# A change to a kernel

A Trainium2 kernel in Tile for eight cores. Each change is traced through the code before it is run; then its result is given, and at the end why.

## The inputs

From the reference program:

~~~python
kernel_name = 'mk_prb_d1_jaxref_r8_14e9fd'
_drawn_inputs = setup_float32
def setup_float32(seed: int=0):
    np.random.seed(seed)
    _w = jnp.asarray
    def _L0_attn_setup():
        import jax, jax.numpy as jnp
        import numpy as np
        B, T = (4, 256)
        D_MODEL = 128
        N_HEADS = 8
        HEAD_DIM = 32
        KV_LRANK = 64
        def _orthogonalize_per_head(w):
            chunks = w.reshape(N_HEADS, HEAD_DIM, D_MODEL)
            def ns(m):
                A = m @ m.T
                Bm = 1.5 * jnp.eye(HEAD_DIM, dtype=m.dtype) - 0.5 * A
                return Bm @ m
            return jax.vmap(ns)(chunks).reshape(w.shape)
        key = jax.random.key(0)
        ks = jax.random.split(key, 6)
        def lin(k, out_dim, in_dim):
            bound = 1.0 / np.sqrt(in_dim)
            return jax.random.uniform(k, (out_dim, in_dim), jnp.float32, -bound, bound)
        Wq = _orthogonalize_per_head(lin(ks[0], N_HEADS * HEAD_DIM, D_MODEL))
        return {'x': jax.random.normal(ks[1], (B, T, D_MODEL), jnp.float32), 'Wq': Wq, 'Wkv_down': lin(ks[2], KV_LRANK, D_MODEL), 'Wk_up': lin(ks[3], N_HEADS * HEAD_DIM, KV_LRANK), 'Wv_up': lin(ks[4], N_HEADS * HEAD_DIM, KV_LRANK), 'Wo': lin(ks[5], D_MODEL, N_HEADS * HEAD_DIM)}
    _L0_attn_in = _L0_attn_setup()
    def _L0_ffn_setup():
        import jax, jax.numpy as jnp
        import numpy as np
        TOP_K = 2
        key = jax.random.key(0)
        ks = jax.random.split(key, 5)
        B, T, D, F, E = (2, 256, 128, 512, 8)
        x = jax.random.normal(ks[0], (B, T, D), dtype=jnp.float32)
        router_w = jax.random.normal(ks[1], (D, E + 1), dtype=jnp.float32) * 0.02
        router_b = jax.random.normal(ks[2], (E + 1,), dtype=jnp.float32) * 0.02
        w1 = jax.random.normal(ks[3], (E, D, F), dtype=jnp.float32) * 0.02
        w2 = jax.random.normal(ks[4], (E, F, D), dtype=jnp.float32) * 0.02
        return {'x': x, 'router_w': router_w, 'router_b': router_b, 'w1': w1, 'w2': w2}
    _L0_ffn_in = _L0_ffn_setup()
    _d = {'L0_attn_x': _L0_attn_in['x'], 'L0_attn_Wq': _L0_attn_in['Wq'], 'L0_attn_Wkv_down': _L0_attn_in['Wkv_down'], 'L0_attn_Wk_up': _L0_attn_in['Wk_up'], 'L0_attn_Wv_up': _L0_attn_in['Wv_up'], 'L0_attn_Wo': _L0_attn_in['Wo'], 'L0_ffn_router_w': _L0_ffn_in['router_w'], 'L0_ffn_router_b': _L0_ffn_in['router_b'], 'L0_ffn_w1': _L0_ffn_in['w1'], 'L0_ffn_w2': _L0_ffn_in['w2']}
    _x0 = _d['L0_attn_x']
    _d['L0_attn_x'] = jax.random.normal(jax.random.fold_in(jax.random.key(0), 1), (4, 1024, 128), dtype=_x0.dtype)
    del _x0
    return _d
def setup_float32(seed=0):
    import zlib
    import numpy as np
    out = dict(_drawn_inputs(seed))
    spreads = {}
    factors = {'L0_attn_Wq': 7.567,
     'L0_attn_Wkv_down': 7.632,
     'L0_attn_Wk_up': 7.562,
     'L0_attn_Wv_up': 6.046,
     'L0_attn_Wo': 6.062,
     'L0_ffn_router_b': 36.296,
     'L0_ffn_w1': 45.68,
     'L0_ffn_w2': 41.517,
     'L0_ffn_router_w': 8.0}
    for name, (base, spread) in spreads.items():
        noise = np.random.default_rng([zlib.crc32(name.encode()), seed]).standard_normal(out[name].shape)
        drawn = base * np.exp(spread * noise) if base else spread * noise
        out[name] = jnp.asarray(drawn.astype(out[name].dtype))
    for name, factor in factors.items():
        out[name] = (out[name] * factor).astype(out[name].dtype)
    return out
def setup_inputs():
    return {k: jnp.asarray(v).astype(jnp.bfloat16) for k, v in setup_float32(0).items()}
~~~

## The kernel

This version passes the check below.

~~~python
from concourse import mybir
import concourse.bass as bass
from concourse.masks import make_identity
dt = mybir.dt
AF = mybir.ActivationFunctionType
ALU = mybir.AluOpType
AX = mybir.AxisListType
F32, BF, FH = dt.float32, dt.bfloat16, dt.float16
SCALE = 32 ** -0.5
EULER = 2.718281828459045
def input_shard_spec():
    return {"L0_attn_x": (("core_a", "core_b"), None, None)}
def kernel(tc, ins, outs):
    nc = tc.nc
    out = outs[0]
    x = ins["L0_attn_x"]
    PE, ACT, DVE, POOL, SP = nc.tensor, nc.scalar, nc.vector, nc.gpsimd, nc.sync
    pid = nc.partition_id()
    half = pid % 2
    with tc.tile_pool(name="sb", bufs=1) as sb, \
         tc.tile_pool(name="pp", bufs=16) as pp, \
         tc.tile_pool(name="psE", bufs=2, space=bass.MemoryType.PSUM) as psE, \
         tc.tile_pool(name="psS", bufs=3, space=bass.MemoryType.PSUM) as psS, \
         tc.tile_pool(name="one", bufs=1, space=bass.MemoryType.PSUM) as one:
        def pE(shape, dtype, name):
            return psE.tile(shape, dtype, name=name, tag="E")
        def pS(shape, dtype, name):
            return psS.tile(shape, dtype, name=name, tag="S")
        xv = x[0].rearrange("(h p n) d -> h p n d", h=2, p=128, n=4)
        x_all = sb.tile([128, 8, 128], BF, name="x_all")
        SP.dma_start(out=x_all[:, 0:4, :], in_=xv[bass.ds(half, 1)].rearrange("h p n d -> p (h n) d"))
        wku_r = sb.tile([128, 2, 64], BF, name="wku_r")
        ACT.dma_start(out=wku_r[:], in_=ins["L0_attn_Wk_up"].rearrange("(j p) d -> p j d", p=128))
        wvu_r = sb.tile([128, 2, 64], BF, name="wvu_r")
        ACT.dma_start(out=wvu_r[:], in_=ins["L0_attn_Wv_up"].rearrange("(j p) d -> p j d", p=128))
        SP.dma_start(out=x_all[:, 4:8, :], in_=xv[bass.ds(1 - half, 1)].rearrange("h p n d -> p (h n) d"))
        wkd = sb.tile([64, 128], BF, name="wkd")
        SP.dma_start(out=wkd[:], in_=ins["L0_attn_Wkv_down"][:, :])
        wq_r = sb.tile([128, 2, 128], BF, name="wq_r")
        SP.dma_start(out=wq_r[:], in_=ins["L0_attn_Wq"].rearrange("(j p) d -> p j d", p=128))
        rw = sb.tile([128, 9], BF, name="rw")
        SP.dma_start(out=rw[:], in_=ins["L0_ffn_router_w"][:, :])
        rb = sb.tile([1, 9], BF, name="rb")
        SP.dma_start(out=rb[:], in_=ins["L0_ffn_router_b"].rearrange("(a e) -> a e", a=1))
        w1 = sb.tile([128, 8, 512], BF, name="w1")
        w1v = ins["L0_ffn_w1"].rearrange("e d f -> d e f")
        for e in range(0, 8, 2):
            SP.dma_start(out=w1[:, e:e + 2, :], in_=w1v[:, e:e + 2])
        wo_r = sb.tile([128, 256], BF, name="wo_r")
        SP.dma_start(out=wo_r[:], in_=ins["L0_attn_Wo"][:, :])
        w2 = sb.tile([128, 8, 4, 128], BF, name="w2")
        w2v = ins["L0_ffn_w2"].rearrange("e (p c) d -> p e c d", c=4)
        SP.dma_start(out=w2[:, 0:4], in_=w2v[:, 0:4])
        SP.dma_start(out=w2[:, 4:8], in_=w2v[:, 4:8])
        with tc.manual_schedule(engines={mybir.EngineType.PE, mybir.EngineType.Activation, mybir.EngineType.DVE, mybir.EngineType.Pool}):
            wz = sb.tile([128, 512], BF, name="wz")
            DVE.memset(wz[:], 0.0)
            idb = sb.tile([128, 128], BF, name="idb")
            make_identity(nc, idb[:])
            ACT.preload_act_table_set("natural_log_exp_and_others")
            epsb = sb.tile([128, 1], F32, name="epsb")
            DVE.memset(epsb[:], 1e-5)
            ones = sb.tile([128, 128], BF, name="ones")
            POOL.memset(ones[:], 1.0)
            wqT = sb.tile([128, 4, 128], FH, name="wqT")
            DVE.memset(wqT[:], 0.0)
            wkT = sb.tile([128, 4, 128], FH, name="wkT")
            DVE.memset(wkT[:], 0.0)
            idh = sb.tile([128, 128], FH, name="idh")
            POOL.tensor_copy(idh[:], idb[:])
            kb = sb.tile([128, 1], F32, name="kb")
            POOL.memset(kb[:], 0.0)
            POOL.memset(kb[32:33, :], 1.0)
            POOL.memset(kb[96:97, :], 1.0)
            iot = sb.tile([128, 9], F32, name="iot")
            POOL.iota(iot[:], [[1, 9]], base=0, channel_multiplier=0, allow_small_or_imprecise_dtypes=True)
            v = sb.tile([128, 8, 8, 33], FH, name="v")
            POOL.memset(v[:, :, :, 32:33], 1.0)
            nm = sb.tile([128, 4, 4, 128], FH, name="nm")
            tw = pE([128, 1024], F32, "tw")
            for i in range(9):
                PE.matmul(tw[:, 0:512], wz[:, 0:128], wz[:], start=True, stop=True)
            t1 = pS([64, 512], BF, "t1")
            for j in range(2):
                PE.transpose(t1[:, j * 128:(j + 1) * 128], wku_r[:, j, :], idb[:])
                PE.transpose(t1[:, 256 + j * 128:256 + (j + 1) * 128], wvu_r[:, j, :], idb[:])
            wkvT = sb.tile([64, 512], BF, name="wkvT")
            ACT.copy(wkvT[:], t1[:])
            st = sb.tile([128, 8, 6], F32, name="st")
            mv = sb.tile([128, 8, 2], F32, name="mv")
            rstd = sb.tile([128, 8], F32, name="rstd")
            lv = sb.tile([128, 8], F32, name="lv")
            nmr = sb.tile([128, 8], F32, name="nmr")
            xn = sb.tile([128, 8, 128], FH, name="xn")
            xnT = sb.tile([128, 1024], FH, name="xnT")
            xq = xnT[:, 0:512]
            def stats(g):
                for n in range(4 * g, 4 * g + 4):
                    DVE.bn_stats(st[:, n, :], x_all[:, n, :])
            def aggr(g):
                for n in range(4 * g, 4 * g + 4):
                    DVE.bn_aggr(mv[:, n, :], st[:, n, :])
            def root(g):
                s_ = slice(4 * g, 4 * g + 4)
                ACT.activation(lv[:, s_], mv[:, s_, 1], AF.Ln, bias=epsb[:])
                ACT.activation(rstd[:, s_], lv[:, s_], AF.Exp, scale=-0.5)
            def xn_dve(n):
                DVE.tensor_scalar(xn[:, n, :], x_all[:, n, :], mv[:, n, 0:1], rstd[:, n:n + 1], ALU.subtract, ALU.mult)
            def xn_act(n):
                ACT.activation(xn[:, n, :], x_all[:, n, :], AF.Identity, bias=nmr[:, n:n + 1], scale=rstd[:, n:n + 1])
            def mknmr(g):
                s_ = slice(4 * g, 4 * g + 4)
                DVE.scalar_tensor_tensor(nmr[:, s_], mv[:, s_, 0], -1.0, rstd[:, s_], ALU.mult, ALU.mult)
            def xpose(g):
                t3 = pS([128, 512], FH, "t3")
                for n in range(4):
                    PE.transpose(t3[:, n * 128:(n + 1) * 128], xn[:, g * 4 + n, :], idh[:])
                DVE.tensor_copy(xnT[:, g * 512:(g + 1) * 512], t3[:])
            stats(0)
            aggr(0)
            root(0)
            t4 = pS([128, 512], BF, "t4")
            for n in range(4):
                PE.transpose(t4[:, n * 128:(n + 1) * 128], x_all[:, n, :], idb[:])
            xrT = sb.tile([128, 512], BF, name="xrT")
            DVE.tensor_copy(xrT[:], t4[:])
            stats(1)
            t0 = pE([128, 256], BF, "t0")
            for j in range(2):
                PE.transpose(t0[:, j * 128:(j + 1) * 128], wq_r[:, j, :], idb[:])
            t2 = pS([128, 512], F32, "t2")
            PE.matmul(t2[:], wkd[:], wkvT[:], start=True, stop=True)
            t5 = pS([128, 6, 16], F32, "t5")
            for n in range(4):
                PE.matmul(t5[:, n, 0:9], xrT[:, n * 128:(n + 1) * 128], rw[:], start=True, stop=True)
            PE.matmul(t5[:, 4, 0:9], ones[:], rw[:], start=True, stop=True)
            PE.matmul(t5[:, 5, 0:9], ones[0:1, :], rb[:], start=True, stop=True)
            mknmr(0)
            xn_act(1)
            xn_dve(0)
            xn_dve(2)
            xn_dve(3)
            ACT.activation(wqT[:].rearrange("d p (h w) -> d p h w", h=2)[:, :, :, 0:32],
                           t0[:].rearrange("d (p h w) -> d p h w", p=4, h=2), AF.Copy, scale=SCALE)
            ACT.copy(wkT[:].rearrange("d p (h w) -> d p h w", h=2)[:, :, :, 0:32],
                     t2[:, 0:256].rearrange("d (p h w) -> d p h w", p=4, h=2))
            wvT = sb.tile([128, 256], FH, name="wvT")
            aggr(1)
            root(1)
            lg = sb.tile([128, 6, 9], F32, name="lg")
            DVE.tensor_copy(lg[:], t5[:, :, 0:9])
            xpose(0)
            qT, kT, qA, Pt, avt = {}, {}, {}, {}, {}
            hT = sb.tile([128, 8, 4, 512], BF, name="hT")
            mx = sb.tile([128, 4, 2, 4, 2], F32, name="mx")
            woT = sb.tile([64, 4, 128], FH, name="woT")
            G = sb.tile([128, 8, 512], BF, name="G")
            def proj_q(p):
                tq = pS([128, 512], F32, "tq")
                PE.matmul(tq[:], wqT[:, p, :], xq, start=True, stop=True)
                qT[p] = sb.tile([128, 512], FH, name=f"qT{p}")
                DVE.tensor_copy(qT[p][:], tq[:])
            def proj_k(p, c):
                if c == 0:
                    kT[p] = sb.tile([128, 1024], FH, name=f"kT{p}")
                tk = pS([128, 512], F32, "tk")
                PE.matmul(tk[:], wkT[:, p, :], xnT[:, c * 512:(c + 1) * 512], start=True, stop=True)
                ACT.activation(kT[p][:, c * 512:(c + 1) * 512], tk[:], AF.Identity, bias=kb[:])
            def proj_kk(p):
                kT[p] = sb.tile([128, 1024], FH, name=f"kT{p}")
                tk = pE([128, 1024], F32, "tk")
                for c in range(2):
                    PE.matmul(tk[:, c * 512:(c + 1) * 512], wkT[:, p, :], xnT[:, c * 512:(c + 1) * 512], start=True, stop=True)
                ACT.activation(kT[p][:], tk[:], AF.Identity, bias=kb[:])
            def proj_v(g):
                tv = pE([128, 4, 256], F32, "tv")
                for n in range(4):
                    PE.matmul(tv[:, n, :], xnT[:, (4 * g + n) * 128:(4 * g + n + 1) * 128], wvT[:], start=True, stop=True)
                ACT.copy(v[:, 4 * g:4 * g + 4, :, 0:32], tv[:].rearrange("k n (h w) -> k n h w", w=32))
            def ffn1(e, c2):
                th = pE([128, 2, 512], F32, "th")
                for i in range(2):
                    c = c2 * 2 + i
                    PE.matmul(th[:, i, :], w1[:, e, :].rearrange("d (p c) -> d c p", c=4)[:, c, :], xq, start=True, stop=True)
                ACT.activation(hT[:, e, 2 * c2:2 * c2 + 2, :], th[:], AF.Gelu)
            def smax(p, n, c):
                tS = [pS([128, 512], F32, "tS") for _ in range(2)]
                for h in range(2):
                    PE.matmul(tS[h][:], qT[p][64 * h:64 * h + 64, n * 128:(n + 1) * 128],
                              kT[p][64 * h:64 * h + 64, c * 512:(c + 1) * 512], start=True, stop=True)
                for h in range(2):
                    DVE.tensor_reduce(mx[:, p, c, n, h:h + 1], tS[h][:], AX.X, ALU.max, negate=True)
            def fin_max(p):
                DVE.tensor_tensor(nm[:, p].rearrange("q n (a b) -> q n a b", a=2)[:, :, :, 32], mx[:, p, 0], mx[:, p, 1], ALU.min)
                tm = pS([128, 512], F32, "tm")
                PE.matmul(tm[:], wqT[:, p, :], xq, start=True, stop=False, skip_group_check=True)
                for n in range(4):
                    PE.matmul(tm[:, n * 128:(n + 1) * 128], nm[:, p, n, :], idh[:], start=False, stop=True, skip_group_check=True)
                qA[p] = sb.tile([128, 512], FH, name=f"qA{p}")
                DVE.tensor_copy(qA[p][:], tm[:])
            acc = one.tile([128, 4, 128], F32, name="acc")
            first = [True]
            def acc_mm(n, lhsT, rhs, stop=False):
                PE.matmul(acc[:, n, :], lhsT, rhs, start=first[0], stop=stop, skip_group_check=True)
                first[0] = False
            def expu(p, kt):
                tE = pE([128, 2, 512], F32, "tE")
                for h in range(2):
                    PE.matmul(tE[:, h, :], kT[p][64 * h:64 * h + 64, kt * 128:(kt + 1) * 128],
                              qA[p][64 * h:64 * h + 64, :], start=True, stop=True)
                P = pp.tile([128, 2, 512], BF, name="P")
                ACT.activation(P[:], tE[:], AF.Exp)
                Pt[p, kt] = P
            def avmm(p, kt):
                if kt == 0:
                    avt[p] = pS([128, 4, 2, 33], F32, "av")
                P = Pt[p, kt]
                for n in range(4):
                    for h in range(2):
                        PE.matmul(avt[p][:, n, h, :], P[:, h, n * 128:(n + 1) * 128], v[:, kt, 2 * p + h, :],
                                  start=(kt == 0 and n == 0 and h == 0), stop=(kt == 7), skip_group_check=True)
            at_ = {}
            def norm1(p):
                a = avt[p]
                R = sb.tile([128, 4, 2], F32, name=f"R{p}")
                DVE.reciprocal(R[:], a[:, :, :, 32])
                at = sb.tile([128, 4, 2, 32], FH, name=f"at{p}")
                DVE.tensor_tensor(at[:], a[:, :, :, 0:32], R[:].unsqueeze(3).to_broadcast([128, 4, 2, 32]), ALU.mult)
                at_[p] = at
            def norm2(p):
                tt = pS([64, 512], FH, "tt")
                for n in range(4):
                    PE.transpose(tt[:, n * 128:(n + 1) * 128], at_[p][:, n].rearrange("q h w -> q (h w)"), idh[:])
                aT = sb.tile([64, 512], FH, name=f"aT{p}")
                DVE.tensor_copy(aT[:], tt[:])
                at_[p] = aT
            def norm3(p):
                for n in range(4):
                    acc_mm(n, at_[p][:, n * 128:(n + 1) * 128], woT[:, p, :], stop=(p == 3))
            def ffn2(i):
                e, c = divmod(i, 4)
                for n in range(4):
                    acc_mm(n, hT[:, e, c, n * 128:(n + 1) * 128], w2[:, e, c, :])
            proj_k(0, 0)
            proj_q(0)
            b49 = [128, 4, 9]
            T49 = lambda nm_: sb.tile(b49, F32, name=nm_)
            lo, l1, l2, l3, u, ex, g1, g2, g = [T49(q) for q in ("lo", "l1", "l2", "l3", "u", "ex", "g1", "g2", "g")]
            POOL.tensor_tensor(l1[:], lg[:, 4:5, :].to_broadcast(b49), mv[:, 0:4, 0:1].to_broadcast(b49), ALU.mult)
            POOL.tensor_tensor(l2[:], lg[:, 0:4, :], l1[:], ALU.subtract)
            POOL.tensor_tensor(l3[:], l2[:], rstd[:, 0:4].unsqueeze(2).to_broadcast(b49), ALU.mult)
            POOL.tensor_tensor(lo[:], l3[:], lg[:, 5:6, :].to_broadcast(b49), ALU.add)
            m8 = sb.tile([128, 4, 8], F32, name="m8")
            i8 = sb.tile([128, 4, 8], dt.uint32, name="i8")
            i8f = sb.tile([128, 4, 2], F32, name="i8f")
            zs = sb.tile([128, 4], F32, name="zs")
            for n in range(4):
                DVE.max(m8[:, n, :], lo[:, n, :])
            POOL.tensor_tensor(u[:], lo[:], m8[:, :, 0:1].to_broadcast(b49), ALU.subtract)
            ACT.activation(ex[:], u[:], AF.Exp)
            ACT.preload_act_table(AF.Gelu)
            for n in range(4):
                DVE.max_index(i8[:, n, :], m8[:, n, :], lo[:, n, :])
            xn_dve(4)
            xn_dve(5)
            xn_dve(6)
            xn_dve(7)
            smax(0, 0, 0)
            xpose(1)
            proj_k(0, 1)
            ffn1(0, 0)
            DVE.tensor_copy(i8f[:], i8[:, :, 0:2])
            ib = iot[:].unsqueeze(1).to_broadcast(b49)
            DVE.tensor_reduce(zs[:], ex[:], AX.X, ALU.add)
            DVE.tensor_tensor(g1[:], ib, i8f[:, :, 0:1].to_broadcast(b49), ALU.is_equal)
            DVE.tensor_tensor(g2[:], ib, i8f[:, :, 1:2].to_broadcast(b49), ALU.is_equal)
            DVE.reciprocal(zs[:], zs[:])
            POOL.tensor_tensor(g1[:], g1[:], g2[:], ALU.add)
            POOL.tensor_tensor(g1[:], ex[:], g1[:], ALU.mult)
            POOL.tensor_tensor(g[:], g1[:], zs[:].unsqueeze(2).to_broadcast(b49), ALU.mult)
            gb = sb.tile([128, 4, 8], BF, name="gb")
            POOL.tensor_copy(gb[:], g[:, :, 0:8])
            POOL.memset(nm[:, 0], 0.0)
            POOL.memset(nm[:, 1:4], 0.0)
            smax(0, 1, 0)
            ACT.copy(wvT[:], t2[:, 256:512])
            def gates():
                t6 = pS([8, 512], BF, "t6")
                for n in range(4):
                    PE.transpose(t6[:, n * 128:(n + 1) * 128], gb[:, n, :], idb[:])
                gT = sb.tile([8, 512], BF, name="gT")
                DVE.tensor_copy(gT[:], t6[:])
                gdram = nc.dram_tensor("gdram", [8, 512], BF)
                SP.dma_start(out=gdram[:, :], in_=gT[:])
                SP.dma_start(out=G[:], in_=gdram[:, :].flatten().rearrange("(a n) -> a n", a=1).to_broadcast([128, 4096]).rearrange("p (e t) -> p e t", e=8))
            def wout():
                t7 = pS([64, 512], BF, "t7")
                for p in range(4):
                    PE.transpose(t7[:, p * 128:(p + 1) * 128], wo_r[:, 64 * p:64 * p + 64], idb[:])
                DVE.tensor_copy(woT[:].rearrange("a p d -> a (p d)"), t7[:])
            alane = [("g", e, c2) for e in range(8) for c2 in range(2)][1:] + [("x", p, kt) for p in range(4) for kt in range(8)]
            alane.insert(2, ("k", 1))
            alane.insert(7, ("k", 2))
            alane.insert(10, ("v", 0))
            alane.insert(12, ("v", 1))
            alane.insert(16, ("k", 3))
            dlane = [(0, n, 0) for n in range(2, 4)] + [(0, n, 1) for n in range(4)]
            for p in range(1, 4):
                dlane += [(p, n, c) for n in range(4) for c in range(2)]
            tA, tD = 0.0, 0.0
            ai, di = 0, 0
            gated = set()
            av_todo = []
            f2 = 0
            gq = []
            gates_done = False
            def flush_gates():
                while gq and gates_done:
                    e = gq.pop(0)
                    for c2 in range(2):
                        POOL.tensor_tensor(hT[:, e, 2 * c2:2 * c2 + 2, :], hT[:, e, 2 * c2:2 * c2 + 2, :],
                                           G[:, e, :].unsqueeze(1).to_broadcast([128, 2, 512]), ALU.mult)
            sdone = {0: 2, 1: 0, 2: 0, 3: 0}
            fin = {}
            def filler():
                nonlocal f2, tD
                if av_todo:
                    av_todo.pop(0)()
            while ai < len(alane) or di < len(dlane):
                flush_gates()
                can_a = ai < len(alane)
                if can_a and alane[ai][0] == "x" and alane[ai][1] not in fin:
                    can_a = False
                if can_a and alane[ai][0] == "x":
                    tA = max(tA, fin[alane[ai][1]] + 1.0)
                if can_a and (tA <= tD or di >= len(dlane)):
                    it = alane[ai]
                    ai += 1
                    if it[0] == "g":
                        ffn1(it[1], it[2])
                        tA += 0.93
                        if it[2] == 1:
                            gq.append(it[1])
                    elif it[0] == "k":
                        proj_kk(it[1])
                        tA += 1.0
                    elif it[0] == "v":
                        proj_v(it[1])
                        tA += 0.95
                    else:
                        _, p, kt = it
                        expu(p, kt)
                        tA += 0.93
                        if p == 3:
                            if kt > 0:
                                avmm(p, kt - 1)
                        elif kt == 7:
                            av_todo += [lambda p=p, i=i: (avmm(p, 2 * i), avmm(p, 2 * i + 1)) for i in range(4)]
                            av_todo += [lambda p=p: norm1(p), lambda p=p: norm2(p), lambda p=p: norm3(p)]
                        if f2 < 32 and (p > 0 or kt > 3):
                            ffn2(f2)
                            f2 += 1
                        filler()
                else:
                    p, n, c = dlane[di]
                    if p not in qT:
                        proj_q(p)
                        tD += 0.6
                    smax(p, n, c)
                    tD += 1.2
                    di += 1
                    sdone[p] += 1
                    if sdone[p] == 8:
                        fin_max(p)
                        tD += 0.8
                        fin[p] = tD
                    if di == 1:
                        gates()
                        gates_done = True
                        tD += 0.4
                    if di == 6:
                        wout()
                        tD += 0.4
                    filler()
            while av_todo:
                filler()
            while f2 < 32:
                ffn2(f2)
                f2 += 1
            avmm(3, 7)
            norm1(3)
            norm2(3)
            norm3(3)
            base = sb.tile([128, 4, 128], F32, name="base")
            POOL.tensor_tensor(base[:], xn[:, 0:4], g[:, :, 8:9].to_broadcast([128, 4, 128]), ALU.mult)
            POOL.tensor_tensor(base[:], base[:], x_all[:, 0:4], ALU.add)
            res = sb.tile([128, 4, 128], BF, name="res")
            DVE.tensor_tensor(res[:], acc[:], base[:], ALU.add)
        every = sb.tile([128, 8, 512], BF, name="every")
        with tc.collective(replica_groups=[list(range(8))], shared_outs=[every[:]], sems=1) as cc:
            (recv,) = cc.sems
            cc.remote_dma_broadcast_einops(every[:], res[:].rearrange("p n d -> p (n d)"), remote_sem=recv, repeat="R p f -> S p R f")
            cc.wait_inc(recv, 16, acquire=[every[:]])
        SP.dma_start(out=out.rearrange("b (h p n) d -> p (b h) (n d)", h=2, p=128, n=4), in_=every[:])
~~~

## The check

Each version is built for the chip and then run in the instruction-level simulator with its race detector on. The run must end, and the outputs must be finite and agree with the reference within bounds. A version can fail by a data race, a semaphore race, a deadlock, NaN or inf, wrong values, a read of memory that it has not written, or a refusal by the build. The simulator fills memory that was never written with NaN and refuses most reads of bytes that still belong to an earlier tile. Tile gives a tile its slot at its first write; tiles of one tag take their slots in the order in which the code first writes them, while other ready work may be reordered; a deadlock over slots is found when the kernel is built. The race detector takes semaphore waits and drains, with what follows from them, as order. Queue order serves between TensorE's matmuls and transposes, except in the row-tile case below; on another engine it does not order a compute instruction's write after an earlier compute instruction's read, whatever the distance. It also counts as data races, when nothing orders them, two engines on one PSUM bank and 32-partition quadrant, reads included; two matmuls from different row tiles of one tiling mode into one bank and quadrant; and two Pool instructions in which different Q7 cores both read or both write the same 16 partitions, the cores being counted from each operand's start partition. A wait on an engine's compute instruction covers its earlier compute instructions. Most reads of SBUF or PSUM bytes last written under another tensor's name are refused, padding included.

## Change 1, to the kernel above

~~~diff
--- before.py
+++ after.py
@@ -33,11 +33,11 @@
         ACT.dma_start(out=wku_r[:], in_=ins["L0_attn_Wk_up"].rearrange("(j p) d -> p j d", p=128))
         wvu_r = sb.tile([128, 2, 64], BF, name="wvu_r")
         ACT.dma_start(out=wvu_r[:], in_=ins["L0_attn_Wv_up"].rearrange("(j p) d -> p j d", p=128))
+        wkd = sb.tile([64, 128], BF, name="wkd")
+        ACT.dma_start(out=wkd[:], in_=ins["L0_attn_Wkv_down"][:, :])
+        wq_r = sb.tile([128, 2, 128], BF, name="wq_r")
+        ACT.dma_start(out=wq_r[:], in_=ins["L0_attn_Wq"].rearrange("(j p) d -> p j d", p=128))
         SP.dma_start(out=x_all[:, 4:8, :], in_=xv[bass.ds(1 - half, 1)].rearrange("h p n d -> p (h n) d"))
-        wkd = sb.tile([64, 128], BF, name="wkd")
-        SP.dma_start(out=wkd[:], in_=ins["L0_attn_Wkv_down"][:, :])
-        wq_r = sb.tile([128, 2, 128], BF, name="wq_r")
-        SP.dma_start(out=wq_r[:], in_=ins["L0_attn_Wq"].rearrange("(j p) d -> p j d", p=128))
         rw = sb.tile([128, 9], BF, name="rw")
         SP.dma_start(out=rw[:], in_=ins["L0_ffn_router_w"][:, :])
         rb = sb.tile([1, 9], BF, name="rb")
@@ -78,8 +78,10 @@
             POOL.memset(v[:, :, :, 32:33], 1.0)
             nm = sb.tile([128, 4, 4, 128], FH, name="nm")
             tw = pE([128, 1024], F32, "tw")
-            for i in range(9):
-                PE.matmul(tw[:, 0:512], wz[:, 0:128], wz[:], start=True, stop=True)
+            def warm(k):
+                for _ in range(k):
+                    PE.matmul(tw[:, 0:512], wz[:, 0:128], wz[:], start=True, stop=True)
+            warm(5)
             t1 = pS([64, 512], BF, "t1")
             for j in range(2):
                 PE.transpose(t1[:, j * 128:(j + 1) * 128], wku_r[:, j, :], idb[:])
@@ -118,38 +120,38 @@
                 DVE.tensor_copy(xnT[:, g * 512:(g + 1) * 512], t3[:])
             stats(0)
             aggr(0)
-            root(0)
+            warm(1)
             t4 = pS([128, 512], BF, "t4")
             for n in range(4):
                 PE.transpose(t4[:, n * 128:(n + 1) * 128], x_all[:, n, :], idb[:])
             xrT = sb.tile([128, 512], BF, name="xrT")
-            DVE.tensor_copy(xrT[:], t4[:])
-            stats(1)
+            ACT.copy(xrT[:], t4[:])
+            root(0)
+            ACT.preload_act_table(AF.Gelu)
+            t2 = pS([128, 512], F32, "t2")
+            PE.matmul(t2[:], wkd[:], wkvT[:], start=True, stop=True)
             t0 = pE([128, 256], BF, "t0")
             for j in range(2):
                 PE.transpose(t0[:, j * 128:(j + 1) * 128], wq_r[:, j, :], idb[:])
-            t2 = pS([128, 512], F32, "t2")
-            PE.matmul(t2[:], wkd[:], wkvT[:], start=True, stop=True)
             t5 = pS([128, 6, 16], F32, "t5")
             for n in range(4):
                 PE.matmul(t5[:, n, 0:9], xrT[:, n * 128:(n + 1) * 128], rw[:], start=True, stop=True)
             PE.matmul(t5[:, 4, 0:9], ones[:], rw[:], start=True, stop=True)
             PE.matmul(t5[:, 5, 0:9], ones[0:1, :], rb[:], start=True, stop=True)
-            mknmr(0)
-            xn_act(1)
-            xn_dve(0)
-            xn_dve(2)
-            xn_dve(3)
-            ACT.activation(wqT[:].rearrange("d p (h w) -> d p h w", h=2)[:, :, :, 0:32],
-                           t0[:].rearrange("d (p h w) -> d p h w", p=4, h=2), AF.Copy, scale=SCALE)
-            ACT.copy(wkT[:].rearrange("d p (h w) -> d p h w", h=2)[:, :, :, 0:32],
-                     t2[:, 0:256].rearrange("d (p h w) -> d p h w", p=4, h=2))
+            warm(3)
+            DVE.tensor_scalar(wqT[:].rearrange("d p (h w) -> d p h w", h=2)[:, :, :, 0:32],
+                              t0[:].rearrange("d (p h w) -> d p h w", p=4, h=2), SCALE, None, ALU.mult)
+            DVE.tensor_copy(wkT[:].rearrange("d p (h w) -> d p h w", h=2)[:, :, :, 0:32],
+                            t2[:, 0:256].rearrange("d (p h w) -> d p h w", p=4, h=2))
             wvT = sb.tile([128, 256], FH, name="wvT")
-            aggr(1)
-            root(1)
             lg = sb.tile([128, 6, 9], F32, name="lg")
+            for n in range(4):
+                xn_dve(n)
             DVE.tensor_copy(lg[:], t5[:, :, 0:9])
+            DVE.bn_stats(st[:, 4, :], x_all[:, 4, :])
             xpose(0)
+            for n in range(5, 8):
+                DVE.bn_stats(st[:, n, :], x_all[:, n, :])
             qT, kT, qA, Pt, avt = {}, {}, {}, {}, {}
             hT = sb.tile([128, 8, 4, 512], BF, name="hT")
             mx = sb.tile([128, 4, 2, 4, 2], F32, name="mx")
@@ -158,6 +160,9 @@
             def proj_q(p):
                 tq = pS([128, 512], F32, "tq")
                 PE.matmul(tq[:], wqT[:, p, :], xq, start=True, stop=True)
+                qT[p] = tq
+            def evac_q(p):
+                tq = qT[p]
                 qT[p] = sb.tile([128, 512], FH, name=f"qT{p}")
                 DVE.tensor_copy(qT[p][:], tq[:])
             def proj_k(p, c):
@@ -192,6 +197,7 @@
                     DVE.tensor_reduce(mx[:, p, c, n, h:h + 1], tS[h][:], AX.X, ALU.max, negate=True)
             def fin_max(p):
                 DVE.tensor_tensor(nm[:, p].rearrange("q n (a b) -> q n a b", a=2)[:, :, :, 32], mx[:, p, 0], mx[:, p, 1], ALU.min)
+            def fin_q(p):
                 tm = pS([128, 512], F32, "tm")
                 PE.matmul(tm[:], wqT[:, p, :], xq, start=True, stop=False, skip_group_check=True)
                 for n in range(4):
@@ -243,38 +249,45 @@
                     acc_mm(n, hT[:, e, c, n * 128:(n + 1) * 128], w2[:, e, c, :])
             proj_k(0, 0)
             proj_q(0)
+            evac_q(0)
+            ACT.copy(wvT[:], t2[:, 256:512])
             b49 = [128, 4, 9]
             T49 = lambda nm_: sb.tile(b49, F32, name=nm_)
-            lo, l1, l2, l3, u, ex, g1, g2, g = [T49(q) for q in ("lo", "l1", "l2", "l3", "u", "ex", "g1", "g2", "g")]
+            lo, l1, l2, l3, u, ex, g1, g2, g, th_, den, num = [
+                T49(q) for q in ("lo", "l1", "l2", "l3", "u", "ex", "g1", "g2", "g", "th_", "den", "num")]
             POOL.tensor_tensor(l1[:], lg[:, 4:5, :].to_broadcast(b49), mv[:, 0:4, 0:1].to_broadcast(b49), ALU.mult)
             POOL.tensor_tensor(l2[:], lg[:, 0:4, :], l1[:], ALU.subtract)
             POOL.tensor_tensor(l3[:], l2[:], rstd[:, 0:4].unsqueeze(2).to_broadcast(b49), ALU.mult)
             POOL.tensor_tensor(lo[:], l3[:], lg[:, 5:6, :].to_broadcast(b49), ALU.add)
+            aggr(1)
+            POOL.tensor_scalar(rstd[:, 4:8], mv[:, 4:8, 1], 1e-5, -0.5, ALU.add, ALU.pow)
             m8 = sb.tile([128, 4, 8], F32, name="m8")
             i8 = sb.tile([128, 4, 8], dt.uint32, name="i8")
             i8f = sb.tile([128, 4, 2], F32, name="i8f")
             zs = sb.tile([128, 4], F32, name="zs")
             for n in range(4):
                 DVE.max(m8[:, n, :], lo[:, n, :])
+            smax(0, 0, 0)
+            ffn1(0, 0)
             POOL.tensor_tensor(u[:], lo[:], m8[:, :, 0:1].to_broadcast(b49), ALU.subtract)
-            ACT.activation(ex[:], u[:], AF.Exp)
-            ACT.preload_act_table(AF.Gelu)
+            ACT.activation(th_[:], u[:], AF.Tanh, scale=0.5)
+            POOL.tensor_scalar(den[:], th_[:], -1.0, 1.0, ALU.mult, ALU.add)
+            POOL.tensor_scalar(num[:], th_[:], 1.0, None, ALU.add)
+            for n in range(4, 8):
+                xn_dve(n)
+            smax(0, 1, 0)
+            xpose(1)
+            DVE.reciprocal(den[:], den[:])
+            POOL.tensor_tensor(ex[:], num[:], den[:], ALU.mult)
             for n in range(4):
                 DVE.max_index(i8[:, n, :], m8[:, n, :], lo[:, n, :])
-            xn_dve(4)
-            xn_dve(5)
-            xn_dve(6)
-            xn_dve(7)
-            smax(0, 0, 0)
-            xpose(1)
-            proj_k(0, 1)
-            ffn1(0, 0)
             DVE.tensor_copy(i8f[:], i8[:, :, 0:2])
             ib = iot[:].unsqueeze(1).to_broadcast(b49)
-            DVE.tensor_reduce(zs[:], ex[:], AX.X, ALU.add)
             DVE.tensor_tensor(g1[:], ib, i8f[:, :, 0:1].to_broadcast(b49), ALU.is_equal)
             DVE.tensor_tensor(g2[:], ib, i8f[:, :, 1:2].to_broadcast(b49), ALU.is_equal)
+            DVE.tensor_reduce(zs[:], ex[:], AX.X, ALU.add)
             DVE.reciprocal(zs[:], zs[:])
+            proj_k(0, 1)
             POOL.tensor_tensor(g1[:], g1[:], g2[:], ALU.add)
             POOL.tensor_tensor(g1[:], ex[:], g1[:], ALU.mult)
             POOL.tensor_tensor(g[:], g1[:], zs[:].unsqueeze(2).to_broadcast(b49), ALU.mult)
@@ -282,8 +295,8 @@
             POOL.tensor_copy(gb[:], g[:, :, 0:8])
             POOL.memset(nm[:, 0], 0.0)
             POOL.memset(nm[:, 1:4], 0.0)
-            smax(0, 1, 0)
-            ACT.copy(wvT[:], t2[:, 256:512])
+            ffn1(0, 1)
+            smax(0, 2, 0)
             def gates():
                 t6 = pS([8, 512], BF, "t6")
                 for n in range(4):
@@ -292,38 +305,51 @@
                 DVE.tensor_copy(gT[:], t6[:])
                 gdram = nc.dram_tensor("gdram", [8, 512], BF)
                 SP.dma_start(out=gdram[:, :], in_=gT[:])
-                SP.dma_start(out=G[:], in_=gdram[:, :].flatten().rearrange("(a n) -> a n", a=1).to_broadcast([128, 4096]).rearrange("p (e t) -> p e t", e=8))
+                for e in range(0, 8, 2):
+                    SP.dma_start(out=G[:, e:e + 2, :], in_=gdram[e:e + 2, :].flatten().rearrange("(a n) -> a n", a=1).to_broadcast([128, 1024]).rearrange("p (e t) -> p e t", e=2))
             def wout():
                 t7 = pS([64, 512], BF, "t7")
                 for p in range(4):
                     PE.transpose(t7[:, p * 128:(p + 1) * 128], wo_r[:, 64 * p:64 * p + 64], idb[:])
                 DVE.tensor_copy(woT[:].rearrange("a p d -> a (p d)"), t7[:])
-            alane = [("g", e, c2) for e in range(8) for c2 in range(2)][1:] + [("x", p, kt) for p in range(4) for kt in range(8)]
+            alane = [("g", e, c2) for e in range(8) for c2 in range(2)][2:] + [("x", p, kt) for p in range(4) for kt in range(8)]
             alane.insert(2, ("k", 1))
             alane.insert(7, ("k", 2))
             alane.insert(10, ("v", 0))
             alane.insert(12, ("v", 1))
             alane.insert(16, ("k", 3))
-            dlane = [(0, n, 0) for n in range(2, 4)] + [(0, n, 1) for n in range(4)]
+            dlane = [("s", 0, 3, 0)] + [("s", 0, n, 1) for n in range(4)]
             for p in range(1, 4):
-                dlane += [(p, n, c) for n in range(4) for c in range(2)]
+                dlane += [("s", p, n, c) for n in range(4) for c in range(2)]
+            for p in range(4):
+                i = max(j for j, d in enumerate(dlane) if d[:2] == ("s", p))
+                dlane.insert(i + 1, ("fa", p))
+                dlane.insert(min(i + 3, len(dlane)), ("fb", p))
+                if p < 3:
+                    dlane.insert(i - 1, ("q", p + 1))
+                    dlane.insert(i + 1, ("qe", p + 1))
+            dlane.insert(1, ("gates",))
+            dlane.insert(7, ("wout",))
             tA, tD = 0.0, 0.0
             ai, di = 0, 0
-            gated = set()
             av_todo = []
             f2 = 0
+            fin = {}
             gq = []
+            tP = 8.0
+            gdone = {}
             gates_done = False
+            projected = {0}
             def flush_gates():
+                nonlocal tP
                 while gq and gates_done:
-                    e = gq.pop(0)
+                    e, t = gq.pop(0)
                     for c2 in range(2):
                         POOL.tensor_tensor(hT[:, e, 2 * c2:2 * c2 + 2, :], hT[:, e, 2 * c2:2 * c2 + 2, :],
                                            G[:, e, :].unsqueeze(1).to_broadcast([128, 2, 512]), ALU.mult)
-            sdone = {0: 2, 1: 0, 2: 0, 3: 0}
-            fin = {}
+                    tP = max(tP, t) + 4.3
+                    gdone[e] = tP + 1.0
             def filler():
-                nonlocal f2, tD
                 if av_todo:
                     av_todo.pop(0)()
             while ai < len(alane) or di < len(dlane):
@@ -331,24 +357,30 @@
                 can_a = ai < len(alane)
                 if can_a and alane[ai][0] == "x" and alane[ai][1] not in fin:
                     can_a = False
+                can_d = di < len(dlane)
+                if can_d and dlane[di][0] == "s" and dlane[di][1] not in projected:
+                    can_d = False
                 if can_a and alane[ai][0] == "x":
-                    tA = max(tA, fin[alane[ai][1]] + 1.0)
-                if can_a and (tA <= tD or di >= len(dlane)):
+                    tA = max(tA, fin[alane[ai][1]] + 0.5)
+                if can_a and (tA <= tD or not can_d):
                     it = alane[ai]
                     ai += 1
                     if it[0] == "g":
                         ffn1(it[1], it[2])
                         tA += 0.93
                         if it[2] == 1:
-                            gq.append(it[1])
+                            gq.append((it[1], tA))
                     elif it[0] == "k":
                         proj_kk(it[1])
+                        projected.add(it[1])
                         tA += 1.0
                     elif it[0] == "v":
                         proj_v(it[1])
                         tA += 0.95
                     else:
                         _, p, kt = it
+                        if p == 0 and kt == 0:
+                            tA += 1.3
                         expu(p, kt)
                         tA += 0.93
                         if p == 3:
@@ -357,31 +389,38 @@
                         elif kt == 7:
                             av_todo += [lambda p=p, i=i: (avmm(p, 2 * i), avmm(p, 2 * i + 1)) for i in range(4)]
                             av_todo += [lambda p=p: norm1(p), lambda p=p: norm2(p), lambda p=p: norm3(p)]
-                        if f2 < 32 and (p > 0 or kt > 3):
-                            ffn2(f2)
-                            f2 += 1
+                        for _ in range(2):
+                            if f2 < 32 and gdone.get(f2 // 4, 1e9) < tA:
+                                ffn2(f2)
+                                f2 += 1
                         filler()
                 else:
-                    p, n, c = dlane[di]
-                    if p not in qT:
-                        proj_q(p)
+                    it = dlane[di]
+                    di += 1
+                    if it[0] == "s":
+                        smax(*it[1:])
+                        tD += 1.2
+                        filler()
+                    elif it[0] == "q":
+                        proj_q(it[1])
+                    elif it[0] == "qe":
+                        evac_q(it[1])
                         tD += 0.6
-                    smax(p, n, c)
-                    tD += 1.2
-                    di += 1
-                    sdone[p] += 1
-                    if sdone[p] == 8:
-                        fin_max(p)
-                        tD += 0.8
-                        fin[p] = tD
-                    if di == 1:
+                    elif it[0] == "fa":
+                        fin_max(it[1])
+                        tD += 0.1
+                    elif it[0] == "fb":
+                        fin_q(it[1])
+                        tD += 0.6
+                        fin[it[1]] = tD
+                    elif it[0] == "gates":
                         gates()
                         gates_done = True
+                        gq.insert(0, (0, 0.0))
                         tD += 0.4
-                    if di == 6:
+                    else:
                         wout()
                         tD += 0.4
-                    filler()
             while av_todo:
                 filler()
             while f2 < 32:
~~~

### Trace

1. Hunks, in order.
 - DMA: `wkd` and `wq_r` loads move from SP to ACT.
 - `warm(k)` replaces nine matmuls into `tw` (tag E), as 5+1+3.
 - xrT copy goes to ACT; `root(0)` follows; Gelu preload is early; t2 is now before t0; `wqT`/`wkT` evacuations go to DVE; all `xn` on DVE; stats(1) is split.
 - `proj_q` is split into `proj_q`/`evac_q` (tag S held between); `fin_max` into `fin_max`/`fin_q`.
 - Router: tanh form of exp, new tiles `th_`, `den`, `num`; `rstd[:,4:8]` by POOL pow; `smax`, `ffn1` moved.
 - `G` loaded by four DMAs; `dlane` holds typed entries; `gdone` gates `ffn2`.

2. Loads. Same tiles, same bytes, and all readers come later through tile dependencies. ACT is an HWDGE issuer, and the Trainium skill's DMA page lists it beside SP. Closed.

3. `tw`. Tag E has 2 slots of 2 banks: `tw` slot 0, `t0` slot 1. `warm(3)` writes `tw` after `t0` is written; only PE touches `tw`, and DVE reads `t0` in other banks. `th` of `ffn1(0,0)` needs one slot: `tw`'s last writer is earlier on PE, `t0` is freed by the `wqT` tensor_scalar. PSUM total: 4 + 3 + 1 = 8 banks, unchanged.

4. Tag S (3 slots), first trips. t1 a, t4 b, t2 c. t5 takes a after `ACT.copy(wkvT)`. t3 takes b after `ACT.copy(xrT)`. tk takes a after the `lg` copy; tq takes b after the `xnT` copy. The tS pair takes slots freed by `kT` (ACT), `evac_q` or `ACT.copy(wvT[:], t2[:, 256:512])`. Each release is emitted before the pair and depends on nothing later.

5. Does the new engine order close a cycle? DVE: four `max`, reduce of smax(0,0,0), xn 4..7, reduce of smax(0,1,0), `xnT` copy, `reciprocal(den)`. POOL: lo, rstd, u, den, num, ex. `max` needs lo; lo needs `lg`. `xn_dve(4)` needs POOL rstd, which needs `aggr(1)`, earlier on DVE. `den` needs ACT tanh, behind the Gelu of `ffn1(0,0)`, whose matmuls follow only smax(0,0,0) on PE. `ex` needs the reciprocal; DVE reaches it once `xpose(1)` is done on PE, and that needs only xn 4..7 and a slot from the reduces. No edge points back.

6. First reads. `mv[:,4:8]` is written by `aggr(1)` from st 4..7: `bn_stats` for 4 before `xpose(0)`, and `range(5, 8)` after. `rstd[:,0:4]` is written by root(0), `[:,4:8]` by POOL before `xn_dve(4)`. `nmr` is now never written, and `mknmr`, its only writer, and `xn_act`, its reader, are never called; it is never read, so there is no stale read. Both `wqT` and `wkT` are zeroed before the partial writes.

7. Values. th = tanh(u/2), so (1+th)/(1-th) = e^u. At u = 0, 1/1 = 1; for very negative u, num goes to about 0 and den to 2. u never exceeds 0, so den stays in [1,2]: no division by zero. (var + 1e-5)^-0.5 equals the old Ln/Exp form. `ALU.pow` on POOL in fp32: the Trainium skill does not say whether the engine takes it; operands are SBUF only, so the PSUM rule is met. New Pool operands all start at partition 0, so cores match.

8. New DVE operands. `tensor_scalar(wqT.., t0.., SCALE, None, ALU.mult)` has one PSUM input and an fp16 SBUF output with partition plus three free dims; `norm1`'s tensor_tensor already has as many. The PSUM page allows bf16 reads. The `t2` bank is read by DVE then ACT; Tile serializes two engines on one bank within a tensor.

9. dlane by hand. Start: s(0,3,0), four s(0,n,1), eight each for p = 1..3 (29). p = 0: i = 4; fa at 5, fb at 7, q1 at 3, qe1 at 5. After gates at 1 and wout at 7: s030, gates, s001, s011, q1, s021, qe1, wout, s031, fa0, s100, fb0, s101... smax counts for p = 0: three before the loop plus five gives 8 of `mx`. p = 1: q2, s130, qe2, s131, fa1, s200, fb1. p = 3: fa3, and fb3 by min(i+3, len) at the end. Every qe precedes its first s.

10. Can `av` + `tq` + two tS overrun three slots? Yes in count: at q3..qe3, `av` of p = 0 may be held. tS0 takes the third slot; the tS1 matmul waits on PE. The reduce of tS0 is next on DVE and needs only tS0's matmul, so it runs and frees the slot for tS1. `evac_q` and `norm1` come after. No cycle. Reuse of one bank by row tiles 0 and 64 is ordered through that reduce. Two `av` at once happen only for p = 3, when `dlane` is exhausted (fin[3] needed) and no tq is live; `tt` uses the third slot.

11. Does the loop get stuck or index past the end? alane: 14 g, with k1 at 2, k2 at 7, v at 10 and 12, k3 at 16, all before the x entries at 19 onward. When `can_d` is false because p is not projected, alane is still at g/k/v, so `can_a` is true. When x is blocked by `fin`, every p is projected and dlane advances. Once di is at the end, `fin` is complete. Closed.

12. Gating. `ffn1(0,0)` and `ffn1(0,1)` are emitted before the loop; `gq.insert(0, (0, 0.0))` comes with gates, and e = 1..7 when c2 == 1. `gdone[e]` is set only after the POOL multiplies are emitted, so `ffn2` reads gated hT. The tail `while f2 < 32` finishes the rest, and the last flush happens before x entries end. The first `acc_mm`, whichever it is, carries start; the other columns then find clear bits and overwrite.

13. `G` chunks: gdram[e:e+2] is 1024 elements, to `[128, 2, 512]`; four chunks cover 8 experts. The write-then-read order on `gdram` is the same tensor dependency, with overlapping rows.

14. Pool `pp`: at most p's 8 plus the next 8 tiles; `av_todo` pops a pair per x, so slots free with emitted releases. `woT` is emitted before fin[0], `v` before any x.

15. Forecast. No race, cycle or unwritten read follows from the printed lines. The riskiest access is the held `tq` beside `av` and a tS pair; it is closed by `DVE.tensor_reduce(... tS[h][:] ...)`, which frees tS0 on its own. What is left is whether the builder takes POOL `pow`, on which nothing printed decides. A pass is expected.

Verdict before the run: it passes the check (chance of passing: 79 in 100).

### Result

The version was refused by the build.

~~~text
AssertionError: tensor_scalar on nc.gpsimd: op0=add and op1=pow must each be one of bypass, add, subtract, mult, max, min, is_equal, is_gt, is_ge, is_le, is_lt, the Pool engine's TENSOR_SCALAR op set (neuron-cc: NCC_IXCG966 "Instruction engine check failed (Pool)"; a bit-vector op pair is a Vector-engine-only form there, NCC_IBIR766). not_equal and the bit-vector ops run on nc.vector.tensor_scalar; divide, pow, mod and abs_max on neither engine's tensor_scalar
~~~

## Trying a fix

Steps 7 and 15 left open whether Pool takes `pow`. The message's op0=add, op1=pow are those of `POOL.tensor_scalar(rstd[:, 4:8], ...)`, and it bars `pow` on DVE too. `root(1)` supplies the value; moving the Gelu preload behind it keeps both roots on the first table set.

~~~diff
--- before.py
+++ after.py
@@ -128,5 +128,4 @@
             ACT.copy(xrT[:], t4[:])
             root(0)
-            ACT.preload_act_table(AF.Gelu)
             t2 = pS([128, 512], F32, "t2")
             PE.matmul(t2[:], wkd[:], wkvT[:], start=True, stop=True)
@@ -261,5 +260,6 @@
             POOL.tensor_tensor(lo[:], l3[:], lg[:, 5:6, :].to_broadcast(b49), ALU.add)
             aggr(1)
-            POOL.tensor_scalar(rstd[:, 4:8], mv[:, 4:8, 1], 1e-5, -0.5, ALU.add, ALU.pow)
+            root(1)
+            ACT.preload_act_table(AF.Gelu)
             m8 = sb.tile([128, 4, 8], F32, name="m8")
             i8 = sb.tile([128, 4, 8], dt.uint32, name="i8")
~~~

`root(1)` reads `mv[:, 4:8, 1]` after `aggr(1)` and writes `rstd[:, 4:8]` before `xn_dve(4)`, using the Ln and Exp form that passed before. On ACT it waits only for DVE work that needs no later ACT result, so no cycle arises, and it takes no PSUM slot. The other Pool `tensor_scalar` calls use only add and mult. The remaining risk is a fault elsewhere in the large reordering that the build's refusal hid. Chance of passing: 83 in 100.

The patched version passed the check.

The pass confirms that the `pow` pair was the fault that stopped the build, and that the reordered router, `dlane` and held `tq` hold in the simulator; the patched version was not run on a chip. The patch cures the fault but gives up the second root on Pool and the Gelu preload before `t2`. No run tested `root(1)` without the preload's move; it may have been enough, since `expu` already runs Exp after Gelu without a preload.

## Why change 1 failed

An ALU op is legal only in the instruction forms whose op set on that engine contains it. The rule comes from the build's message, and shapes, memory and ordering play no part. Before the change, `root(1)` formed the same power on ACT as a Ln followed by an Exp with `scale=-0.5`, so no ALU op had to express it.

On a chip. The build refuses this version, so no program exists and nothing reaches a chip.

The trace in hindsight. Step 7 went wrong. It raised the question of `ALU.pow` on POOL, then answered a different one, that the operands are in SBUF. Step 15 named the same point as undecided and still forecast a pass at 79. The printed code gave a warning: the passing kernel has no `pow` and no `POOL.tensor_scalar` at all, so the line was new in both engine form and op. The code alone raised the risk without proving the refusal.

Step 9 reads the inserts correctly. For p = 0, `dlane.insert(i + 1, ("qe", p + 1))` runs after `q` has shifted the list, so `qe1` lands just before the last s of p = 0. Its count of 29 s entries and the eight `mx` fills are right, and the patched version passed with this order unchanged.

To carry over. When a change introduces an ALU op in an engine's instruction form that the passing kernel never uses, check the op against that form's own set: `tensor_scalar` refuses `pow` on Pool and on DVE, while the Ln and Exp pair on ACT gives the same power.
